# A change to a kernel

A Trainium2 kernel in raw Bass. Each change is traced through the code before it is run; then its result is given, and at the end why.

## The inputs

From the reference program:

~~~python
kernel_name = 'mk_adaln_d1_jaxref_r4_5c3852'
~~~

The reference program's inputs, by name, type and shape:

~~~text
L0_attn_x: float32 [2, 4096, 256]
L0_attn_time_maa_x: float32 [256]
L0_attn_time_maa: float32 [4, 1, 1, 256]
L0_attn_maa_w1: float32 [128, 256]
L0_attn_maa_w2: float32 [4, 32, 256]
L0_attn_decay_w1: float32 [64, 256]
L0_attn_decay_w2: float32 [64, 256]
L0_attn_aaa_w1: float32 [16, 256]
L0_attn_aaa_w2: float32 [16, 256]
L0_attn_kkk_w1: float32 [16, 256]
L0_attn_kkk_w2: float32 [16, 256]
L0_attn_gate_w1: float32 [128, 256]
L0_attn_gate_w2: float32 [128, 256]
L0_attn_ma_w1: float32 [16, 256]
L0_attn_ma_w2: float32 [16, 256]
L0_attn_mk_w1: float32 [16, 256]
L0_attn_mk_w2: float32 [16, 256]
L0_attn_time_decay: float32 [256]
L0_attn_time_faaaa: float32 [256]
L0_attn_time_aaaaa: float32 [256]
L0_attn_time_misc_a: float32 [256]
L0_attn_time_misc_k: float32 [256]
L0_attn_Wr: float32 [256, 256]
L0_attn_Wk: float32 [256, 256]
L0_attn_Wv: float32 [256, 256]
L0_attn_Wo: float32 [256, 256]
L0_attn_ln_w: float32 [256]
L0_attn_ln_b: float32 [256]
L0_ffn_wqkv: float32 [2, 256, 1536]
L0_ffn_q_scale: float32 [2, 64]
L0_ffn_k_scale: float32 [2, 64]
L0_ffn_wo: float32 [2, 512, 256]
L0_ffn_ln_g: float32 [2, 256]
L0_ffn_ln_b: float32 [2, 256]
L0_ffn_w1: float32 [2, 256, 1364]
L0_ffn_b1: float32 [2, 1364]
L0_ffn_w2: float32 [2, 682, 256]
L0_ffn_b2: float32 [2, 256]
L0_c: float32 [2, 256]
L0_wmod: float32 [256, 1536]
~~~

## The kernel

This version passes the check below. Parts that the changes do not touch are left out, as marked.

~~~python
import math
import concourse.bass as bass
from concourse import mybir
from contextlib import ExitStack
F32 = mybir.dt.float32
BF16 = mybir.dt.bfloat16
ALU = mybir.AluOpType
ACT = mybir.ActivationFunctionType
AX = mybir.AxisListType
P = 128
NB = 2
C = 256
CC = C // P
HS = 16
CH = 16
NCH = P // CH
HP = P // HS
QH = 32
HQ = QH // HS
# ... lines 20 to 24 left out
MW = 128
FULL = MT - 1
TAIL = 64
WT = 2 * FULL + 1
START = 2
# ... lines 30 to 37 left out
VECS = ["maa_x", "faaaa", "ln_w", "ln_b", "onerow"]
# ... lines 39 to 47 left out
        self.sem, self.step, self.ahead = sem, step, ahead
    def after(self, unit, back=0):
        return (unit + (self.ahead + 1 - back)) * self.step
def signals(nc, ctx, names, streams, tag, ahead=START):
    out = {}
    for item in names.split():
        name, _, step = item.partition(":")
        made = [Signal(ctx.enter_context(nc.semaphore(f"{tag}_{name}{b}")), int(step or 1), ahead) for b in range(streams)]
        out[name] = made
    return out
# ... lines 58 to 60 left out
        for sem in plain[k::5]:
# ... lines 62 to 81 left out
def setup_stage(nc, persist, a):
    modc, rows, constant = persist["modc"], persist["rows"], persist["const"]
    with ExitStack() as ctx:
        sb = lambda n, s, d=F32: ctx.enter_context(nc.sbuf_tensor(n, s, d))
        sem = lambda n: ctx.enter_context(nc.semaphore(n))
# ... lines 87 to 100 left out
        pr = [ctx.enter_context(nc.psum_tensor(f"prow{k}", [P, 512], F32)) for k in range(2)]
        s_in, s_ex, s_v, s_sc, s_mm, s_rr, s_end = map(sem, ["su_in", "su_ex", "su_v", "su_sc", "su_mm", "su_rr", "su_end"])
        with nc.Block() as block:
# ... lines 104 to 123 left out
            def _(dve):
# ... lines 125 to 137 left out
                for k in range(2):
                    last = nc.vector.tensor_copy(rraw[:, 512 * k:512 * (k + 1)], pr[k][:])
# ... lines 140 to 156 left out
            def _(pe):
# ... lines 158 to 164 left out
                for q, j in enumerate((2, 5)):
                    for b in range(NB):
                        for k in range(CC):
                            last = nc.tensor.matmul(pr[q][:, b * C:(b + 1) * C], scb[:, k, b, :], wmod[:, k, j * C:(j + 1) * C],
                                                    start=(k == 0), stop=(k == CC - 1))
                last.then_inc(s_mm, 1)
def mix_stage(nc, persist, a, T):
# ... lines 172 to 175 left out
    with ExitStack() as ctx:
        one = lambda n, s: ctx.enter_context(nc.sbuf_tensor(n, s, F32))
        sb = lambda n, s: [one(f"{n}{b}", s) for b in range(NB)]
# ... lines 179 to 189 left out
        px, py, k2, rk3 = one("px", [P, NB, C]), one("py", [P, NB, C]), one("k2", [P, NB, C]), one("rk3", [P, NB, C])
# ... lines 191 to 197 left out
        bank = [[ctx.enter_context(nc.psum_tensor(f"mx{n}{b}", [P, 512], F32)) for n in "ABCD"] for b in range(NB)]
        S = signals(nc, ctx, "x_in:16 stats mean_var xn xT h xx lo lot pm01 pm23 tm01 tm23 xm01 xm23 hidden rk_ps v_ps th rk v "
                    "da_ps mm_ps g_ps kk_ps kk abs_z ta tmm g sq norm_ps clamped vT_ps vT log_sig kkn ba a_t q_t bk rk3 rk_ps2 rkv "
                    "bkT_ps bkT bk_cm g_stored:16 cm_stored:16 t_stored:128", NB, "mx")
        B2 = signals(nc, ctx, "ln_var rstd carry exp_z ln_z ln_norm inv_norm px py k2 sig wm ek cum gam gami k3 gl gl_out:16", 1, "mxb")
        B2 = {k_: v_[0] for k_, v_ in B2.items()}
        s_w, s_c = persist["s_mixw"], ctx.enter_context(nc.semaphore("mx_c"))
# ... lines 205 to 210 left out
        vc = lambda name, c: vec[:, VECS.index(name), c:c + 1]
        with nc.Block() as block:
# ... lines 213 to 228 left out
                        sp.wait_ge(S["bkT"][b].sem, S["bkT"][b].after(i))
# ... lines 230 to 253 left out
            def _(dve):
# ... lines 255 to 268 left out
                def mixed(b, i, j):
# ... lines 270 to 273 left out
                    nc.vector.tensor_tensor(tm[b][:, 2 * j:2 * j + 2], bank[b][2 + j][:].rearrange("p (g c t) -> p g c t", g=2, c=CC),
                                            xx[b][:].unsqueeze(1).broadcast_to([P, 2, CC, P]), ALU.mult).then_inc(S[done][b].sem, 1)
# ... lines 276 to 292 left out
                                                   ).then_inc(B2["py"].sem, 1)
                def gated_k(i):
                    dve.wait_ge(B2["py"].sem, B2["py"].after(i))
# ... lines 296 to 394 left out
                for c in range(CC):
                    nc.vector.tensor_scalar(shift_w[:, 0, c], w2("maa1")[:, c], vc("maa_x", c), None, ALU.mult).then_inc(s_c, 1)
# ... lines 397 to 407 left out
            def _(pool):
# ... lines 409 to 422 left out
                def last_decay(i):
                    nc.gpsimd.tensor_copy(gl[:].rearrange("p c b g -> p b g c"), gam[:, :, :, :, CH]).then_inc(B2["gl"].sem, 1)
# ... lines 425 to 442 left out
            def _(act):
# ... lines 444 to 450 left out
                def carry(i):
                    nc.scalar.copy(h[:, :, :, 0], h[:, :, :, P]).then_inc(B2["carry"].sem, 1)
# ... lines 453 to 471 left out
                def copy_rk(b, i):
                    act.wait_ge(S["rk_ps"][b].sem, S["rk_ps"][b].after(i))
                    act.wait_ge(S["q_t"][b].sem, S["q_t"][b].after(i, 1))
                    nc.scalar.copy(rk[:, b].rearrange("p x n -> p (x n)"), bank[b][0][:]).then_inc(S["rk"][b].sem, 1)
                def copy_v(b, i):
                    act.wait_ge(S["v_ps"][b].sem, S["v_ps"][b].after(i))
                    act.wait_ge(S["rkv"][b].sem, S["rkv"][b].after(i, 1))
                    nc.scalar.copy(v[b][:].rearrange("p c t -> p (c t)"), bank[b][2][:, 0:C]).then_inc(S["v"][b].sem, 1)
# ... lines 480 to 489 left out
                def copy_g(b, i):
                    act.wait_ge(S["g_ps"][b].sem, S["g_ps"][b].after(i))
                    act.wait_ge(S["g_stored"][b].sem, S["g_stored"][b].after(i, 1))
                    nc.scalar.copy(gr[b][:, 0].rearrange("p c t -> p (c t)"), bank[b][2][:, C:2 * C]).then_inc(S["g"][b].sem, 1)
# ... lines 494 to 529 left out
                def copy_bkT(b, i):
                    act.wait_ge(S["bkT_ps"][b].sem, S["bkT_ps"][b].after(i))
                    nc.scalar.copy(vt[b][:, :, 1:3].rearrange("t h x g i -> t (x g) h i"),
                                   bank[b][1][:].rearrange("t (q h i) -> t q h i", h=HP, i=HS)).then_inc(S["bkT"][b].sem, 1)
                def copy_cm(b, i):
                    act.wait_ge(S["bk"][b].sem, S["bk"][b].after(i))
                    act.wait_ge(S["cm_stored"][b].sem, S["cm_stored"][b].after(i, 1))
                    nc.scalar.copy(cm[b][:, :, 1].rearrange("p c g y t -> p (g y) c t"),
                                   bk[b][:].rearrange("p g y (c t) -> p (g y) c t", t=CH)).then_inc(S["bk_cm"][b].sem, 1)
# ... lines 539 to 602 left out
            def _(pe):
# ... lines 604 to 629 left out
                def hidden(b, i):
                    pe.wait_ge(S["xm01"][b].sem, S["xm01"][b].after(i))
                    pe.wait_ge(S["bkT"][b].sem, S["bkT"][b].after(i, 1))
# ... lines 633 to 741 left out
def scan_stage(nc, persist, a, T):
    NU = 2 * (T // P)
    UC = NCH // 2
    BG = NB * CC
    LEAD = 4
    const, ident = persist["const"], persist["ident"]
    with ExitStack() as ctx:
# ... lines 749 to 757 stand in the diff
        part = [sb(f"part{k}", [P, UC, 4, BG, CH]) for k in range(2)]
        d_at, d_q = ([sb(f"{n}{k}", [P, 2 * BG, HQ, CH]) for k in range(2)] for n in ("d_at", "d_q"))
        SQ, PAD = CH * CH, CH * CH + CH
        prob, sol = ([sb(f"{n}{k}", [P, PAD]) for k in range(2)] for n in ("prob", "sol"))
        step_, half_ = sb("step", [P, (CH // 2) ** 3]), sb("half", [P, (CH // 2) ** 2])
        causal, headmask, eye = sb("causal", [P, 2, CH]), sb("headmask", [P, HQ]), sb("eye", [P, CH, CH])
        state = [sb(f"state{k}", [P, BG, HS]) for k in range(2)]
        p_sb, sa_sb, s_sum = sb("p", [P, BG, HS]), sb("sa", [P, BG, HS]), sb("ssum", [P, BG, HS])
        y = [sb(f"y{k}", [P, UC, BG, HS]) for k in range(2)]
        dev, ysq = (sb(n, [P, UC * BG, HS]) for n in ("dev", "ysq"))
        yn = sb("yn", [P, NCH, BG, HS])
        mean, mean16, var, lnv, rs = (sb(n, [P, UC * BG]) for n in ("mean", "mean16", "var", "lnv", "rs"))
        ps = lambda n: ctx.enter_context(nc.psum_tensor("sc_" + n, [P, 512], F32))
        P_ps, SA_ps, S_ps = (ps(n) for n in ("P", "SA", "S"))
        Y_ps, AB_ps = ([ps(f"{n}{k}") for k in range(2)] for n in ("Y", "AB"))
        first16 = lambda bank: bank[:, 0:BG * QH].rearrange("p (q r i) -> p q r i", q=BG, i=HS)[:, :, 0, :]
        LATE = LEAD + LEAD * UC
        S = signals(nc, ctx, "bk_x aq ab_ps att_sb", 1, "sc", ahead=LEAD)
        S.update(signals(nc, ctx, "v_c d_at", 1, "sc", ahead=LATE - 1))
# ... lines 777 to 783 stand in the diff
        s_c, s_chain, s_state, s_pass, s_free = (ctx.enter_context(nc.semaphore(n)) for n in
                                                 ("sc_const", "sc_chain", "sc_state0", "sc_pass", "sc_free"))
        s_w = persist["s_w"]
        start_signals(nc, (s_c, s_chain, s_state, s_pass, s_free, s_w), {k_: [v_] for k_, v_ in S.items()}, Hf, Wn)
        chain = [0]
        def shift(w, k, units):
            return w + (k + units) // 2, (k + units) % 2
        def first_chunk(w, k):
            return w * NCH + k * UC
# ... lines 793 to 803 left out
        def exists(w, k, units):
            return not isinstance(w, int) or 2 * w + k + units < NU
        with nc.Block() as block:
            @block.sync
            def _(sp):
                sp.dma_start(causal[:], a["causal"]).then_inc(s_c, 16)
                sp.dma_start(headmask[:], a["headmask"]).then_inc(s_c, 16)
                sp.dma_start(eye[:], a["eye16"][:, 0]).then_inc(s_c, 16)
                def freed(name, n):
                    if not isinstance(n, int) or n >= 0:
                        sp.wait_ge(S[name].sem, S[name].after(n))
                        sp.sem_inc(s_free, 1)
                def load_early(w, k):
                    if not isinstance(w, int) or 2 * w + k >= 2:
                        sp.wait_ge(S["ab_ps"].sem, S["ab_ps"].after(first_chunk(w, k) + UC - 1, 2 * UC))
                        sp.sem_inc(s_free, 1)
# ... lines 820 to 838 stand in the diff
                    sp.dma_start(gl[k][:].rearrange("p c q -> p (c q)"),
                                 a["gl"][bass.ds(w, 1), :, k * UC:(k + 1) * UC].rearrange("o p c b g -> (o p) (c b g)")
                                 ).then_inc(Hf["gl_in"][k].sem, 16)
                def load_part(w, k):
                    sp.wait_ge(Hf["part_out"][k].sem, Hf["part_out"][k].after(w))
                    sp.sem_inc(s_free, 1)
                    for name in ("d_at", "d_q"):
                        freed(name, first_chunk(w, k) - 1 - UC)
                    sp.dma_start(part[k][:, :, 1:4].rearrange("p c z q t -> p c (z q t)"),
                                 a["part"][bass.ds(w * 2 + k, 1)].rearrange("o p (c n) -> (o p) c n", c=UC)
                                 ).then_inc(Hf["part_in"][k].sem, 16)
                def pose(w, k):
                    u = bass.ds(w * 2 + k, 1)
                    sp.wait_ge(S["att_sb"].sem, S["att_sb"].after(first_chunk(w, k) + UC - 1))
                    for c in range(UC):
                        sp.dma_start(a["att"][u, c * BG:(c + 1) * BG].rearrange("o q h m t -> (o h m) q t"), att[k][:, c, 0]
                                     ).then_inc(Hf["att_out"][k].sem, 16)
                    sp.dma_start(a["part"][u].rearrange("o p (c n) -> (o p) c n", c=UC),
                                 att[k][:, :, 1:4].rearrange("p c z q t -> p c (z q t)")
                                 ).then_inc(Hf["part_out"][k].sem, 16)
                def load_problem(w, k):
                    sp.wait_ge(Hf["att_out"][k].sem, Hf["att_out"][k].after(w))
                    sp.wait_ge(Hf["solved"][k].sem, Hf["solved"][k].after(w, 1))
                    sp.dma_start(prob[k][:, 0:SQ], a["att"][bass.ds(w * 2 + k, 1)].rearrange("o q h m t -> (o q h) (m t)")
                                 ).then_inc(Hf["prob_in"][k].sem, 16)
                def store_solution(w, k):
                    sp.wait_ge(Hf["solved"][k].sem, Hf["solved"][k].after(w))
                    sp.dma_start(a["inv"][bass.ds(w * 2 + k, 1)].rearrange("o q h m t -> (o q h) (m t)"), sol[k][:, 0:SQ]
                                 ).then_inc(Hf["inv_out"][k].sem, 16)
                def load_t(w, k):
                    sp.wait_ge(Hf["inv_out"][k].sem, Hf["inv_out"][k].after(w))
                    freed("d_at", first_chunk(w, k) - 1 - UC)
                    for c in range(UC):
                        sp.dma_start(part[k][:, c, 0], a["inv"][bass.ds(w * 2 + k, 1), c * BG:(c + 1) * BG].rearrange("o q h m t -> (o h m) q t")
                                     ).then_inc(Hf["tt_in"][k].sem, 16)
                def store_y(w, heads):
                    sp.wait_ge(Hf["yn"][1].sem, Hf["yn"][1].after(w))
                    for h in heads:
# ... lines 877 to 883 stand in the diff
                load_early(0, 1)
                pose(0, 0)
                load_problem(0, 0)
                load_early(1, 0)
                pose(0, 1)
# ... lines 889 to 892 left out
                load_part(0, 0)
                load_t(0, 0)
                load_early(2, 0)
                load_problem(1, 0)
                pose(1, 1)
# ... lines 898 to 910 stand in the diff
                    if k and len(heads):
                        store_y(w - 1, heads)
                    if exists(w, k, 2):
                        load_late(*shift(w, k, 2))
                    if exists(w, k, 2):
                        store_solution(*shift(w, k, 2))
                    if exists(w, k, LEAD):
                        pose(*shift(w, k, LEAD))
                    if not k and len(heads):
                        store_y(w - 1, heads)
                    if not exists(w, k, LEAD):
# ... lines 922 to 938 left out
            def _(pool):
                def expand(dst, src):
                    return nc.gpsimd.tensor_tensor(dst[:], src.unsqueeze(2).broadcast_to([P, 2 * BG, HQ, CH]),
                                                   headmask[:].unsqueeze(1).unsqueeze(3).broadcast_to([P, 2 * BG, HQ, CH]), ALU.mult)
                def prepare(w, k, c):
                    m = first_chunk(w, k) + c
                    pool.wait_ge(Hf["early_in"][k].sem, Hf["early_in"][k].after(w))
                    pool.wait_ge(S["ab_ps"].sem, S["ab_ps"].after(m, 2))
                    expand(bkx[c % 2], early[k][:, c, 1].rearrange("p b g y t -> p (b g y) t")).then_inc(S["bk_x"].sem, 1)
                def use(w, k, c):
                    n = first_chunk(w, k) + c
                    if c == 0:
# ... lines 951 to 957 stand in the diff
                        prepare(u // 2, u % 2, c)
# ... lines 959 to 970 stand in the diff
                            use(*shift(w, k, 1), c + 2 - UC)
                halfwise(pool, unit)
            @block.tensor
            def _(pe):
                mm = nc.tensor.matmul
# ... lines 976 to 978 left out
                def plane(z):
                    return lambda q: z * BG + q
                def token(x):
                    return lambda q: (q // CC * 2 + x) * CC + q % CC
                def product(c, x):
                    for q in range(BG):
                        for at in tiles:
                            last = mm(AB_ps[c][at, (x * BG + q) * QH:(x * BG + q + 1) * QH],
                                      bkx[c][at, 2 * q + x].rearrange("p h t -> p (h t)"), aq[c][at, q], start=True, stop=True)
                    return last
                def products(m, c):
                    pe.wait_ge(S["bk_x"].sem, S["bk_x"].after(m))
                    pe.wait_ge(S["aq"].sem, S["aq"].after(m))
                    pe.wait_ge(S["att_sb"].sem, S["att_sb"].after(m, 2))
                    pe.sem_inc(s_pass, 1)
# ... lines 994 to 1002 left out
                def value_part(n, c):
                    pe.wait_ge(S["v_c"].sem, S["v_c"].after(n))
                    pe.wait_ge(S["d_at"].sem, S["d_at"].after(n))
                    pe.sem_inc(s_pass, 1)
                    stacked(P_ps, d_at[c], plane(1), vc[c], True, False)
                def chunk(n, c, more, follow):
                    s_in, Y = state[c], Y_ps[c]
                    pe.wait_ge(S["tok_x"].sem, S["tok_x"].after(n))
                    pe.wait_ge(S["s_sb"].sem, S["s_sb"].after(n, 1))
                    pe.sem_inc(s_pass, 1)
# ... lines 1013 to 1015 left out
                    pe.sem_inc(s_pass, 1)
                    stacked(Y, d_q[c], plane(1), vc[c], False, False)
                    pe.wait_ge(S["p_sb"].sem, S["p_sb"].after(n))
                    pe.sem_inc(s_pass, 1)
                    stacked(SA_ps, d_at[c], plane(0), p_sb, True, True).then_inc(S["sa_ps"].sem, 1)
                    stacked(S_ps, bkT[c], token(1), vc[c], True, False)
                    if more:
                        pe.wait_ge(S["bk_x"].sem, S["bk_x"].after(n + LEAD * UC))
                        pe.sem_inc(s_pass, 1)
                        product(c, 0)
                    pe.wait_ge(S["sa_sb"].sem, S["sa_sb"].after(n))
                    pe.sem_inc(s_pass, 1)
                    stacked(S_ps, bkT[c], token(0), sa_sb, False, True).then_inc(S["s_ps"].sem, 1)
                    if more:
                        product(c, 1).then_inc(S["ab_ps"].sem, 1)
                    stacked(Y, d_q[c], plane(0), sa_sb, False, True).then_inc(S["y_ps"].sem, 1)
                    if follow:
                        value_part(n + 1, 1 - c)
                with pe.Fori(0, LEAD * UC // 2) as i:
                    for c in range(2):
                        products(2 * i + c, c)
                pe.wait_ge(s_state, 1)
                value_part(0, 0)
                with pe.Fori(0, (NU - LEAD) * UC // 2) as i:
                    for c in range(2):
                        chunk(2 * i + c, c, True, True)
                with pe.Fori((NU - LEAD) * UC // 2, NU * UC // 2 - 1) as i:
                    for c in range(2):
                        chunk(2 * i + c, c, False, True)
                for c in range(2):
                    chunk(NU * UC - 2 + c, c, False, c == 0)
            @block.scalar
            def _(act):
                def inner(w, k, c):
                    n = first_chunk(w, k) + c
                    if c == 0:
                        act.wait_ge(Hf["part_in"][k].sem, Hf["part_in"][k].after(w))
                    act.wait_ge(S["y_ps"].sem, S["y_ps"].after(n, 2))
                    for h in range(HQ):
                        last = nc.scalar.activation(d_q[c % 2][:, :, h, :], part[k][:, c, 2:4].rearrange("p z q t -> p (z q) t"),
                                                    ACT.Copy, scale=headmask[:, h:h + 1])
                    last.then_inc(S["d_q"].sem, 1)
                def copy_aq(w, k, c):
                    m = first_chunk(w, k) + c
                    act.wait_ge(Hf["early_in"][k].sem, Hf["early_in"][k].after(w))
                    act.wait_ge(S["ab_ps"].sem, S["ab_ps"].after(m, 2))
# ... lines 1062 to 1070 stand in the diff
                def root(w, k):
                    act.wait_ge(Hf["var"][k].sem, Hf["var"][k].after(w))
                    nc.scalar.activation(lnv[:], var[:], ACT.Ln, scale=1.0 / HS, bias=const[:, 3:4]).then_inc(Hf["lnv"][k].sem, 1)
                    act.wait_ge(Hf["lnv"][k].sem, Hf["lnv"][k].after(w))
                    nc.scalar.activation(rs[:], lnv[:], ACT.Exp, scale=-0.5).then_inc(Hf["rs"][k].sem, 1)
                def chunk(w, k, c, follow):
                    n = first_chunk(w, k) + c
                    nxt = (w, k, c + 1) if c < UC - 1 else (*shift(w, k, 1), 0)
                    act.wait_ge(S["p_ps"].sem, S["p_ps"].after(n))
                    act.wait_ge(S["sa_ps"].sem, S["sa_ps"].after(n, 1))
                    nc.scalar.copy(p_sb[:], first16(P_ps)).then_inc(S["p_sb"].sem, 1)
                    if follow:
                        copy_v(*nxt)
                    if c < UC - 1 and exists(w, k, LEAD):
                        copy_aq(*shift(w, k, LEAD), c + 1)
                    if c == UC - 1 and exists(w, k, LEAD + 1):
# ... lines 1087 to 1093 left out
                    act.wait_ge(S["y_ps"].sem, S["y_ps"].after(n, 1))
                    nc.scalar.copy(sa_sb[:], first16(SA_ps)).then_inc(S["sa_sb"].sem, 1)
                    if follow:
                        inner(*nxt)
                    act.wait_ge(S["y_ps"].sem, S["y_ps"].after(n))
# ... lines 1099 to 1101 left out
                    nc.scalar.copy(y[k][:, c], first16(Y_ps[c % 2])).then_inc(S["y_sb"].sem, 1)
# ... lines 1103 to 1110 left out
                def unit(w, k):
                    for c in range(UC):
                        chunk(w, k, c, c < UC - 1 or exists(w, k, 1))
# ... lines 1114 to 1117 left out
            def _(dve):
                dve.wait_ge(s_c, 48)
                nc.vector.memset(state[0][:], 0.0).then_inc(s_state, 1)
                def mask_products(w, k, c):
                    m = first_chunk(w, k) + c
                    dve.wait_ge(S["ab_ps"].sem, S["ab_ps"].after(m))
                    if c == 0:
                        dve.wait_ge(Hf["att_out"][k].sem, Hf["att_out"][k].after(w, 1))
                        dve.wait_ge(Hf["part_out"][k].sem, Hf["part_out"][k].after(w, 1))
                    nc.vector.tensor_tensor(att[k][:, c].rearrange("p (y x) q t -> p y (x q) t", x=2),
# ... lines 1128 to 1143 stand in the diff
                    both = [P, n, n, n]
                    return nc.vector.tensor_tensor(dst.rearrange("p (r t m) -> p r t m", r=n, t=n), lhs.unsqueeze(2).broadcast_to(both),
                                                   rhs.rearrange("p m t -> p t m").unsqueeze(1).broadcast_to(both), ALU.mult)
                def solve(w, k, part_):
                    N, X = prob[k], sol[k]
                    n16, x16 = (t[:, 0:SQ].rearrange("p (r t) -> p r t", t=CH) for t in (N, X))
                    n4, x4, n8, x8 = blocks(N, 4, 4), blocks(X, 4, 4), blocks(N, 2, 8), blocks(X, 2, 8)
                    if part_ == 0:
                        dve.wait_ge(Hf["prob_in"][k].sem, Hf["prob_in"][k].after(w))
                        dve.wait_ge(Hf["inv_out"][k].sem, Hf["inv_out"][k].after(w, 1))
                        nc.vector.tensor_tensor(x16, n16, eye[:], ALU.add).then_inc(s_chain, 1)
                        chain[0] += 1
                        for m in (1, 2):
# ... lines 1157 to 1159 left out
                            nc.vector.tensor_tensor(prod, n4[:, :, m:m + 1, m + 1:4].broadcast_to(both),
                                                    x4[:, :, 0:m, m:m + 1].broadcast_to(both), ALU.mult).then_inc(s_chain, 1)
# ... lines 1162 to 1165 left out
                    if part_ == 1:
                        dve.wait_ge(s_chain, chain[0])
                        for e in range(2):
                            last = cube(step_[:, 64 * e:64 * e + 64], x8[:, e, 0:4, 0:4], n8[:, e, 0:4, 4:8], 4)
                        last.then_inc(s_chain, 1)
# ... lines 1171 to 1175 left out
                        for e in range(2):
                            last = cube(step_[:, 64 * e:64 * e + 64], half_[:, 16 * e:16 * e + 16].rearrange("p (r m) -> p r m", m=4), x8[:, e, 4:8, 4:8], 4)
                        last.then_inc(s_chain, 1)
                        chain[0] += 1
                        dve.wait_ge(s_chain, chain[0])
                        for e in range(2):
                            last = nc.vector.tensor_reduce(x8[:, e, 0:4, 4:8], step_[:, 64 * e:64 * e + 64].rearrange("p (r t m) -> p r t m", r=4, t=4),
                                                           AX.X, ALU.add)
                        last.then_inc(s_chain, 1)
# ... lines 1185 to 1192 left out
                    if part_ == 3:
# ... lines 1194 to 1197 left out
                        nc.vector.tensor_reduce(x16[:, 0:8, 8:16], step_[:].rearrange("p (r t m) -> p r t m", r=8, t=8), AX.X, ALU.add
                                                ).then_inc(Hf["solved"][k].sem, 1)
                        dve.sem_clear(s_chain)
                        chain[0] = 0
                def deviations(w, k):
                    yk = y[k][:].rearrange("p c q i -> p (c q) i")
                    dve.wait_ge(S["y_sb"].sem, S["y_sb"].after(first_chunk(w, k) + UC - 1))
                    nc.vector.tensor_reduce(mean[:], yk, AX.X, ALU.add).then_inc(Hf["sum"][k].sem, 1)
                    dve.wait_ge(Hf["sum"][k].sem, Hf["sum"][k].after(w))
                    nc.vector.tensor_scalar(mean16[:], mean[:], 1.0 / HS, None, ALU.mult).then_inc(Hf["mean"][k].sem, 1)
                    dve.wait_ge(Hf["mean"][k].sem, Hf["mean"][k].after(w))
                    nc.vector.tensor_tensor(dev[:], yk, mean16[:].unsqueeze(2).broadcast_to([P, UC * BG, HS]), ALU.subtract
# ... lines 1210 to 1212 left out
                    nc.vector.tensor_reduce(var[:], ysq[:], AX.X, ALU.add).then_inc(Hf["var"][k].sem, 1)
                def normalised(w, k):
                    dve.wait_ge(Hf["rs"][k].sem, Hf["rs"][k].after(w))
                    dve.wait_ge(y_out.sem, y_out.after(w, 1))
                    nc.vector.tensor_tensor(yn[:, k * UC:(k + 1) * UC].rearrange("p c q i -> p (c q) i"), dev[:],
# ... lines 1218 to 1227 stand in the diff
                    dve.wait_ge(S["s_sb"].sem, S["s_sb"].after(n, 1))
                    nc.vector.tensor_tensor(s_sum[:], first16(S_ps), state[c % 2][:], ALU.add).then_inc(S["s_sum"].sem, 1)
                    dve.wait_ge(S["s_sum"].sem, S["s_sum"].after(n))
                    if c == 0:
                        dve.wait_ge(Hf["gl_in"][k].sem, Hf["gl_in"][k].after(w))
                    nc.vector.tensor_tensor(state[(c + 1) % 2][:], s_sum[:],
                                            gl[k][:, c].unsqueeze(2).broadcast_to([P, BG, HS]),
                                            ALU.mult).then_inc(S["s_sb"].sem, 1)
                    if exists(w, k, LEAD):
                        mask_products(*shift(w, k, LEAD), c)
                    if not (isinstance(w, int) and w == 0 and k == 0):
                        before = shift(w, k, -1)
# ... lines 1240 to 1248 left out
                for c in range(UC):
                    solve(0, 0, c)
                for c in range(UC):
                    mask_products(1, 0, c)
                for c in range(UC):
# ... lines 1254 to 1260 stand in the diff
                halfwise(dve, unit)
                deviations(NU // 2 - 1, 1)
                variances(NU // 2 - 1, 1)
                normalised(NU // 2 - 1, 1)
def gate_stage(nc, persist, a, T):
    NW = T // P
    modc, rows, vec, const, ident = (persist[k] for k in ("modc", "rows", "vec", "const", "ident"))
    with ExitStack() as ctx:
        sb = lambda n, s: [ctx.enter_context(nc.sbuf_tensor(f"ga_{n}{k}", s, F32)) for k in range(2)]
        wo = ctx.enter_context(nc.sbuf_tensor("ga_wo", [P, CC, C], F32))
        wos = [ctx.enter_context(nc.sbuf_tensor(f"ga_wos{b}", [P, CC, C], F32)) for b in range(NB)]
# ... lines 1272 to 1277 left out
        ps = lambda n: [ctx.enter_context(nc.psum_tensor(f"ga_{n}{k}", [P, 512], F32)) for k in range(2)]
        y_ps, o_ps, x_ps = ps("Y"), ps("O"), ps("X")
        w1, lngb, b1c = (persist[k_] for k_ in ("w1", "lngb", "b1c"))
        w1n, b1 = ctx.enter_context(nc.sbuf_tensor("ga_w1n", [P, CC, WT * MW], F32)), ctx.enter_context(nc.sbuf_tensor("ga_b1", [MW, 2, WT], F32))
        b_ps = ctx.enter_context(nc.psum_tensor("ga_B", [P, 512], F32))
        S = signals(nc, ctx, "y_in:16 gr_in:16 x_in:16 yT yl z1 z out_ps xa stats mean_var ln_var rstd xn xT h0 xa_out:16 h0_out:32", 2, "ga")
        s_c, s_ws, s_zero, s_w1, s_b1, s_bias, s_w1s, s_kept = (ctx.enter_context(nc.semaphore(f"ga_{n}"))
# ... lines 1285 to 1287 left out
        def pairs(engine, slot, second_layer=lambda: None):
# ... lines 1289 to 1298 left out
        with nc.Block() as block:
            @block.sync
            def _(sp):
                def load_y(k, i):
                    sp.wait_ge(S["yT"][k].sem, S["yT"][k].after(i, 1))
                    sp.dma_start(yt[k][:].rearrange("p b n -> p (b n)"),
                                 a["y_tok"][bass.ds(i * 2 + k, 1)].rearrange("o t c b g h i -> (o c) t (b g h i)")).then_inc(S["y_in"][k].sem, 16)
# ... lines 1306 to 1309 left out
                def load_x(k, i):
                    sp.wait_ge(S["xa"][k].sem, S["xa"][k].after(i, 1))
                    sp.dma_start(xt[k][:], a["x"][:, bass.ds((i * 2 + k) * P, P), :].rearrange("b p n -> p b n")).then_inc(S["x_in"][k].sem, 16)
                def store_xa(k, i):
                    sp.wait_ge(S["xa"][k].sem, S["xa"][k].after(i))
                    sp.dma_start(a["xa"][:, bass.ds((i * 2 + k) * P, P), :].rearrange("b p n -> p b n"), xa[k][:]).then_inc(S["xa_out"][k].sem, 16)
# ... lines 1316 to 1395 left out
            def _(dve):
# ... lines 1397 to 1434 left out
                for b in range(NB):
                    last = nc.vector.tensor_tensor(wos[b][:], wo[:], rows[:, b * C:(b + 1) * C].unsqueeze(1).broadcast_to([P, CC, C]), ALU.mult)
                last.then_inc(s_ws, 1)
# ... lines 1438 to 1442 left out
                def second_weights():
                    dve.wait_ge(s_bias, 2)
                    nc.vector.tensor_tensor(b1c[:, 1], b_ps[:, WT:2 * WT], b1[:, 1], ALU.add)
                    for k in range(CC):
                        last = nc.vector.tensor_scalar(w1n[:, k], w1n[:, k], lngb[:, 1, 0, k:k + 1], None, ALU.mult)
                    last.then_inc(s_w1s, 1)
                pairs(dve, slot, second_weights)
            @block.tensor
            def _(pe):
# ... lines 1452 to 1482 left out
                def biases(l, w):
                    for m in range(WT):
                        for k in range(CC):
                            last = nc.tensor.matmul(b_ps[:, l * WT + m:l * WT + m + 1], w[:, k, m * MW:(m + 1) * MW], lngb[:, l, 1, k:k + 1],
                                                    start=(k == 0), stop=(k == CC - 1))
                    last.then_inc(s_bias, 1)
# ... lines 1489 to 1494 left out
def local_stage(nc, persist, a, T):
# ... lines 1496 to 1500 left out
    with ExitStack() as ctx:
# ... lines 1502 to 1521 left out
        bank = [[ctx.enter_context(nc.psum_tensor(f"l{n}{s}", [P, 512], F32)) for n in "ABCD"] for s in range(NB)]
        sems = {n: ctx.enter_context(nc.semaphore(f"l_{n}")) for n in ("wm", "set", "prep", "zero", "free", "wqkv", "wo", "w1", "w2")}
        R = signals(nc, ctx, "tab", 1, "lr")
        S = signals(nc, ctx, "q_ps k_ps v_ps qsq ksq v_sb ss_q ss clamped ln_n rn rq8 kn qm qr k12 kr qT_ps kT_ps qT kT "
                    "mask0 wo_ps carry x1 x1_sum mean_ps dev dsq dsq_sum var_ps ln_v rstd hn w2_ps hout "
                    "out:16", 2, "l")
# ... lines 1528 to 1532 left out
        I = [signals(nc, ctx, "h_in:8 rot_in:8", 2, f"li{w}_") for w in range(2)]
# ... lines 1534 to 1563 left out
        with nc.Block() as block:
            @block.sync
            def _(sp):
                def load_h(s, u, w, l):
# ... lines 1568 to 1571 left out
                    sp.sem_inc(sems["free"], 1)
                    sp.dma_start(hT[s][w][:], (a["h1"] if l else a["h0"])[s, :, :, bass.ds(v * P, P + 1)]).then_inc(I[w]["h_in"][s].sem, 16)
                def load_rot(u, w, l):
                    sp.wait_ge(tab_made.sem, tab_made.after(u, 2))
                    sp.sem_inc(sems["free"], 1)
                    sp.dma_start(rot[w][:], a["rotary"][bass.ds((u - l * NW) * P, P)]).then_inc(I[w]["rot_in"][0].sem, 16)
                def load_xa(s, u):
                    v = u - NW
                    sp.wait_ge(Z["outt"][s].sem, Z["outt"][s].after(v, 1))
                    sp.sem_inc(sems["free"], 1)
                    sp.dma_start(xat[s][:], a["xa"][s, bass.ds(v * P, P), :]).then_inc(Z["xa_in"][s].sem, 16)
                def store(s, u, l):
                    v = u - l * NW
                    if l:
                        sp.wait_ge(Z["outt"][s].sem, Z["outt"][s].after(v))
                        sp.sem_inc(sems["free"], 1)
                        sp.dma_start(a["out"][s, bass.ds(v * P, P), :], outt[s][:]).then_inc(S["out"][s].sem, 16)
                    else:
                        sp.wait_ge(S["hout"][s].sem, S["hout"][s].after(u))
                        sp.sem_inc(sems["free"], 1)
                        sp.dma_start(a["h1"][s, :, :, bass.ds(u * P + 1, P)], hout[s][:]).then_inc(S["out"][s].sem, 16)
# ... lines 1593 to 1625 left out
                def last(s, u, w):
# ... lines 1627 to 1632 left out
            def _(pool):
# ... lines 1634 to 1668 left out
                def scale(s, u):
# ... lines 1670 to 1672 left out
                    tt(hn[s][:], dev[s][:], rstd[s][:].unsqueeze(1).broadcast_to([P, CC, P]), ALU.mult).then_inc(S["hn"][s].sem, 1)
# ... lines 1674 to 1708 left out
                def last(s, u, w):
# ... lines 1710 to 1715 left out
            def _(dve):
# ... lines 1717 to 1743 left out
                def norm_k(s, u):
                    dve.wait_ge(S["rn"][s].sem, S["rn"][s].after(u))
                    dve.wait_ge(S["kr"][s].sem, S["kr"][s].after(u, 1))
                    tt(kn[s][:], bank[s][1][:].rearrange("p (h d) -> p h d", h=HEADS),
                       rn[s][:, HEADS:].unsqueeze(2).broadcast_to([P, HEADS, DH]), ALU.mult).then_inc(S["kn"][s].sem, 1)
# ... lines 1749 to 1836 left out
                def first():
                    dve.wait_ge(sems["wm"], 16)
                    dve.wait_ge(sems["set"], 1)
                    for s in range(NB):
                        nc.vector.tensor_copy(mask[s][0][:, 0, :], wm[:, P:2 * P])
                        last = nc.vector.tensor_copy(mask[s][1][:].rearrange("p x n -> p (x n)"), wm[:])
# ... lines 1843 to 1895 left out
                def last(s, u, w):
# ... lines 1897 to 1924 left out
            def _(act):
# ... lines 1926 to 2032 left out
                def last(s, u, w):
# ... lines 2034 to 2040 left out
            def _(pe):
# ... lines 2042 to 2205 left out
                def last(s, u, w):
# ... lines 2207 to 2214 left out
def run_stages(nc, a, T, stages=("setup", "mix", "scan", "gate", "local")):
    with ExitStack() as ctx:
        sb = lambda n, s: ctx.enter_context(nc.sbuf_tensor(n, s, F32))
# ... lines 2218 to 2274 left out
    before, own = np.where(kx < q, neg, 0), np.where(kx > q, neg, 0)
# ... lines 2276 to 2324 left out
~~~

## The check

Each version is built for the chip and then run in the instruction-level simulator with its race detector on. The run must end, and the outputs must be finite and agree with the reference within bounds. A version can fail by a data race, a semaphore race, a deadlock, NaN or inf, wrong values, a read of memory that it has not written, or a refusal by the build. The simulator fills memory that was never written with NaN and refuses most reads of bytes that still belong to an earlier tile.

## Change 1, to the kernel above

~~~diff
--- before.py
+++ after.py
@@ -749,9 +749,8 @@
         sb = lambda n, s: ctx.enter_context(nc.sbuf_tensor("sc_" + n, s, F32))
         early = [sb(f"early{k}", [P, UC, 2, NB, CC, 2, CH]) for k in range(2)]
         late = [sb(f"late{k}", [P, UC, NB, CC, 2, CH]) for k in range(2)]
-        tok = [sb(f"tok{k}", [P, UC, NB, 2, CC, HS]) for k in range(2)]
+        tok = [sb(f"tok{k}", [P, UC, NB, 3, CC, HS]) for k in range(2)]
         gl = [sb(f"gl{k}", [P, UC, BG]) for k in range(2)]
-        v = [sb(f"v{k}", [P, UC, BG, HS]) for k in range(2)]
         bkx, aqx, bkT = ([sb(f"{n}{c}", [P, 2 * BG, HQ, CH]) for c in range(2)] for n in ("bkx", "aqx", "bkT"))
         aq, vc = [sb(f"aq{k}", [P, BG, 2 * CH]) for k in range(2)], [sb(f"vc{k}", [P, BG, HS]) for k in range(2)]
         att = [sb(f"att{k}", [P, UC, 4, BG, CH]) for k in range(2)]
@@ -777,7 +776,7 @@
         S.update(signals(nc, ctx, "tok_x d_q p_ps p_sb sa_ps sa_sb s_ps s_sum y_ps y_sb", 1, "sc", ahead=LATE))
         S.update(signals(nc, ctx, "s_sb", 1, "sc", ahead=LATE + 1))
         S = {k_: v_[0] for k_, v_ in S.items()}
-        Hf = signals(nc, ctx, "early_in:16 v_in:16 late_in:32 gl_in:16 part_in:16 tt_in:64 att_out:64 part_out:16 prob_in:16 solved inv_out:16 "
+        Hf = signals(nc, ctx, "early_in:16 late_in:32 gl_in:16 part_in:16 tt_in:64 att_out:64 part_out:16 prob_in:16 solved inv_out:16 "
                      "sum mean dev ysq var lnv rs yn", 2, "sh")
         Wn = signals(nc, ctx, "y_out:128", 1, "sw")
         y_out = Wn["y_out"][0]
@@ -820,19 +819,14 @@
                     sp.dma_start(early[k][:].rearrange("p c x b g y t -> p (c x b g y t)"),
                                  a["cm"][bass.ds(w, 1), :, k * UC:(k + 1) * UC].rearrange("o p c x b g y t -> (o p) (c x b g y t)")
                                  ).then_inc(Hf["early_in"][k].sem, 16)
-                def load_v(w, k):
-                    sp.wait_ge(S["v_c"].sem, S["v_c"].after(first_chunk(w, k) + UC - 1, 2 * UC))
-                    sp.sem_inc(s_free, 1)
-                    sp.dma_start(v[k][:].rearrange("p c (b g) i -> p (c b) (g i)", b=NB),
-                                 a["tok"][bass.ds(w, 1), :, k * UC:(k + 1) * UC, :, 0].rearrange("o p c b g i -> (o p) (c b) (g i)")
-                                 ).then_inc(Hf["v_in"][k].sem, 16)
                 def load_late(w, k):
                     freed("tok_x", first_chunk(w, k) - 1 - UC)
                     sp.dma_start(late[k][:].rearrange("p c b g y t -> p c (b g y t)"),
                                  a["cm"][bass.ds(w, 1), :, k * UC:(k + 1) * UC, 0].rearrange("o p c b g y t -> (o p) c (b g y t)")
                                  ).then_inc(Hf["late_in"][k].sem, 16)
-                    sp.dma_start(tok[k][:].rearrange("p c b x g i -> p (c b) (x g i)"),
-                                 a["tok"][bass.ds(w, 1), :, k * UC:(k + 1) * UC, :, 1:3].rearrange("o p c b x g i -> (o p) (c b) (x g i)")
+                    freed("v_c", first_chunk(w, k) - 1 - UC)
+                    sp.dma_start(tok[k][:].rearrange("p c b x g i -> p (c b x g i)"),
+                                 a["tok"][bass.ds(w, 1), :, k * UC:(k + 1) * UC].rearrange("o p c b x g i -> (o p) (c b x g i)")
                                  ).then_inc(Hf["late_in"][k].sem, 16)
                 def load_gl(w, k):
                     freed("s_sb", first_chunk(w, k) - 1 - UC)
@@ -877,7 +871,6 @@
                         sp.dma_start(a["y_tok"][bass.ds(w, 1), :, :, :, :, h].rearrange("o t c b g i -> (o t) (c b g) i"),
                                      yn[h * CH:(h + 1) * CH].rearrange("t c q i -> t (c q) i")).then_inc(y_out.sem, 16)
                 load_early(0, 0)
-                load_v(0, 0)
                 load_late(0, 0)
                 load_late(0, 1)
                 load_gl(0, 0)
@@ -898,13 +891,13 @@
                 store_solution(0, 1)
                 def unit(w, k):
                     heads = (range(HP // 2, HP) if k else range(HP // 2)) if not isinstance(w, int) or w > 0 else range(0)
+                    if exists(w, k, 1):
+                        n1 = shift(w, k, 1)
+                        load_t(*n1)
+                        load_part(*n1)
                     if exists(w, k, LEAD + 1):
                         load_early(*shift(w, k, LEAD + 1))
                     if exists(w, k, 1):
-                        n1 = shift(w, k, 1)
-                        load_v(*n1)
-                        load_part(*n1)
-                        load_t(*n1)
                         load_gl(*n1)
                     if exists(w, k, 3):
                         load_problem(*shift(w, k, 3))
@@ -951,7 +944,20 @@
                         pool.wait_ge(Hf["late_in"][k].sem, Hf["late_in"][k].after(w))
                     pool.wait_ge(S["y_ps"].sem, S["y_ps"].after(n, 2))
                     expand(aqx[c % 2], late[k][:, c].rearrange("p b g y t -> p (b g y) t"))
-                    expand(bkT[c % 2], tok[k][:, c].rearrange("p b x g i -> p (b x g) i")).then_inc(S["tok_x"].sem, 1)
+                    nc.gpsimd.tensor_tensor(bkT[c % 2][:].rearrange("p (b n) h i -> p b n h i", b=NB)[:, 0],
+                                            tok[k][:, c, 0, 1:3].rearrange("p x g i -> p (x g) i").unsqueeze(2).broadcast_to([P, BG, HQ, HS]),
+                                            headmask[:].unsqueeze(1).unsqueeze(3).broadcast_to([P, BG, HQ, HS]), ALU.mult)
+                    nc.gpsimd.tensor_tensor(bkT[c % 2][:].rearrange("p (b n) h i -> p b n h i", b=NB)[:, 1],
+                                            tok[k][:, c, 1, 1:3].rearrange("p x g i -> p (x g) i").unsqueeze(2).broadcast_to([P, BG, HQ, HS]),
+                                            headmask[:].unsqueeze(1).unsqueeze(3).broadcast_to([P, BG, HQ, HS]), ALU.mult
+                                            ).then_inc(S["tok_x"].sem, 1)
+                def diagonals(w, k, c):
+                    n = first_chunk(w, k) + c
+                    if c == 0:
+                        pool.wait_ge(Hf["part_in"][k].sem, Hf["part_in"][k].after(w))
+                        pool.wait_ge(Hf["tt_in"][k].sem, Hf["tt_in"][k].after(w))
+                    pool.wait_ge(S["y_ps"].sem, S["y_ps"].after(n, 2))
+                    expand(d_at[c % 2], part[k][:, c, 0:2].rearrange("p z q t -> p (z q) t")).then_inc(S["d_at"].sem, 1)
                 pool.wait_ge(s_c, 48)
                 for u in range(LEAD):
                     for c in range(UC):
@@ -959,12 +965,17 @@
                 prepare(LEAD // 2, 0, 0)
                 use(0, 0, 0)
                 use(0, 0, 1)
+                diagonals(0, 0, 0)
                 def unit(w, k):
                     for c in range(UC):
                         if c < UC - 1 and exists(w, k, LEAD):
                             prepare(*shift(w, k, LEAD), c + 1)
                         if c == UC - 1 and exists(w, k, LEAD + 1):
                             prepare(*shift(w, k, LEAD + 1), 0)
+                        if c < UC - 1:
+                            diagonals(w, k, c + 1)
+                        elif exists(w, k, 1):
+                            diagonals(*shift(w, k, 1), 0)
                         if c + 2 < UC:
                             use(w, k, c + 2)
                         elif exists(w, k, 1):
@@ -1062,9 +1073,9 @@
                     nc.scalar.copy(aq[c % 2][:], bg(early[k][:, c, 0].rearrange("p b g y t -> p b g (y t)"))).then_inc(S["aq"].sem, 1)
                 def copy_v(w, k, c):
                     n = first_chunk(w, k) + c
-                    act.wait_ge(Hf["v_in"][k].sem, Hf["v_in"][k].after(w))
+                    act.wait_ge(Hf["late_in"][k].sem, Hf["late_in"][k].after(w))
                     act.wait_ge(S["y_ps"].sem, S["y_ps"].after(n, 2))
-                    nc.scalar.copy(vc[c % 2][:], v[k][:, c]).then_inc(S["v_c"].sem, 1)
+                    nc.scalar.copy(vc[c % 2][:].rearrange("p (b g) i -> p b (g i)", b=NB), tok[k][:, c, :, 0].rearrange("p b g i -> p b (g i)")).then_inc(S["v_c"].sem, 1)
                 def squares(w, k):
                     act.wait_ge(Hf["dev"][k].sem, Hf["dev"][k].after(w))
                     nc.scalar.activation(ysq[:], dev[:], ACT.Square).then_inc(Hf["ysq"][k].sem, 1)
@@ -1128,16 +1139,6 @@
                                             AB_ps[c % 2][:, 0:2 * BG * QH].rearrange("p (n y t) -> p y n t", y=2, t=CH),
                                             causal[:].unsqueeze(2).broadcast_to([P, 2, 2 * BG, CH]),
                                             ALU.mult).then_inc(S["att_sb"].sem, 1)
-                def diagonals(w, k, c):
-                    n = first_chunk(w, k) + c
-                    if c == 0:
-                        dve.wait_ge(Hf["part_in"][k].sem, Hf["part_in"][k].after(w))
-                        dve.wait_ge(Hf["tt_in"][k].sem, Hf["tt_in"][k].after(w))
-                    dve.wait_ge(S["y_ps"].sem, S["y_ps"].after(n, 2))
-                    nc.vector.tensor_tensor(d_at[c % 2][:], part[k][:, c, 0:2].rearrange("p z q t -> p (z q) t").unsqueeze(2)
-                                            .broadcast_to([P, 2 * BG, HQ, CH]),
-                                            headmask[:].unsqueeze(1).unsqueeze(3).broadcast_to([P, 2 * BG, HQ, CH]), ALU.mult
-                                            ).then_inc(S["d_at"].sem, 1)
                 def blocks(t, n, size):
                     return t[:].rearrange("p (d m) -> p d m", d=n)[:, :, 0:size * CH].rearrange("p d (r t) -> p d r t", t=CH)
                 def cube(dst, lhs, rhs, n):
@@ -1218,10 +1219,6 @@
                                             rs[:].unsqueeze(2).broadcast_to([P, UC * BG, HS]), ALU.mult).then_inc(Hf["yn"][k].sem, 1)
                 def chunk(w, k, c):
                     n = first_chunk(w, k) + c
-                    if c < UC - 1:
-                        diagonals(w, k, c + 1)
-                    elif exists(w, k, 1):
-                        diagonals(*shift(w, k, 1), 0)
                     if exists(w, k, 2):
                         solve(*shift(w, k, 2), c)
                     dve.wait_ge(S["s_ps"].sem, S["s_ps"].after(n))
@@ -1254,7 +1251,6 @@
                     solve(0, 1, c)
                 for c in range(UC):
                     mask_products(1, 1, c)
-                diagonals(0, 0, 0)
                 def unit(w, k):
                     for c in range(UC):
                         chunk(w, k, c)
~~~

### Trace

1. Hunks in order.
- `tok[k]` grows from 2 to 3 planes and `v[k]` disappears.
- `Hf` loses `v_in`.
- `load_v` goes. `load_late` now adds `freed("v_c", ...)` and loads all planes of `a["tok"]`.
- The prologue loses `load_v(0, 0)`.
- SP `unit` issues `load_t`, `load_part`, `load_early`, `load_gl`; before, `load_early` came first and `load_part` preceded `load_t`.
- Pool `use` writes `bkT` in two instructions.
- `diagonals` moves from DVE to Pool: its definition, its first call and its calls in `unit`.
- ACT `copy_v` waits on `late_in` and reads `tok[k][:, c, :, 0]`.

2. Shapes and space. UC = 4, BG = 4, CC = 2, HQ = 2. `tok[k]` goes from 4·2·2·2·16·4 = 2048 bytes to 3072, and `v[k]` was 4·4·16·4 = 1024, so SBUF use is unchanged. In `use`, `bkT[c % 2]` is [P, 8, 2, 16]; split by b it gives [P, 4, 2, 16] halves. The source `tok[k][:, c, 0, 1:3]` is [P, 2, 2, 16]; x steps 32 and g steps 16, so `(x g)` merges to 4 rows. Row b·4 + x·2 + g is the old order and matches `token`, `(q // CC * 2 + x) * CC + q % CC`. In `copy_v`, both views are [P, 2, 32], row b·2 + g as before.

3. Does the DMA still see the right DRAM planes? The old slices `:, 0` and `1:3` cover planes 0 to 2, and the new destination has 3. The declaration of `a["tok"]` is left out. Mix's `vt[b][:, :, 1:3]` fits three planes, and no printed line contradicts it.

4. Can `tok[k]` be overwritten too early? `load_late(1, 0)` is issued in unit (0,0): first chunk 8, so it waits `tok_x` and `v_c` of 8 − 1 − 4 = 3. Chunk 3 is the last of (0,0), the previous user of `tok[0]`. Pool's reads of planes 1:3 end with `tok_x`, and ACT's reads of plane 0 end with `v_c`. The tok DMA follows both waits in SP order. The late DMA follows only `tok_x`, and `late` is read only by Pool, before that increment. For (0,0) and (0,1) the index is −5 or −1, so `freed` skips. Both readers are covered.

5. `late_in` now has two waiters, Pool and ACT. The late DMA of (1,0) can add to `late_in[0]` before ACT has run its wait for (0,0) at chunk 3, since `use(0, 0, 3)` does not follow `copy_v(0, 0, 3)`. Can that later increment stand in for a missing earlier one? The target is (0 + 3)·32 = 96. Before `tok_x` of chunk 3, Pool passed `pool.wait_ge(Hf["late_in"][k].sem, Hf["late_in"][k].after(w))` under `c == 0`, so all 96 were already there. That wait leads through `tok_x` to the new DMA. A later increment only lifts a value already at the target. The second half of the next 32 additionally waits on `v_c`. The ACT wait is thus met by one set of increments only.

6. Pool `diagonals`: bytes. `expand(d_at[c % 2], part[k][:, c, 0:2]...)` has [P, 8, 16] as source, [P, 8, 2, 16] as output and the same mask product as on DVE. All operands are SBUF, legal on Pool; no partition crosses. Waits carried over: `part_in`, `tt_in` at c == 0, and `y_ps.after(n, 2)`. PE reads `d_at[c]` in `value_part(n)` and in the `SA_ps` product, both before `y_ps(n)`; the write for n + 2 waits on `y_ps(n)`. The Trainium skill's TensorE page says matmuls complete in program order, so that wait covers the reads.

7. `load_t` before `load_part`: `load_t` writes plane 0 of `part[k]`, read only by `diagonals`, and waits on `d_at`. `load_part` writes planes 1:4 after `d_at` and `d_q`. Planes are disjoint, and the DRAM sources `inv` and `part` carry their own waits, `inv_out` and `part_out`. The swap exposes nothing.

8. Pool order against PE. In chunk n Pool does `prepare(n+17)`, `diagonals(n+1)`, `use(n+2)`, waiting for `ab_ps(n+15)`, `y_ps(n−1)` and `y_ps(n)`. PE chunk n needs `bk_x(n+16)` from Pool's chunk n − 1, `tok_x(n)` from chunk n − 2 and `d_at(n)` from chunk n − 1. At n = 0 these are `prepare(2, 0, 0)`, `use(0, 0, 0)` and `diagonals(0, 0, 0)`, all before the loop. The tail `value_part(n + 1)` needs `diagonals(n+1)`, which waits only on `y_ps(n−1)`. Every dependence points back. The last unit skips `diagonals(*shift(w, k, 1), 0)`, and PE's last chunk has `follow` false.

9. Can Pool block at the unit edge? At c = 3 of unit u it needs `part_in` and `tt_in` of u + 1. SP issues those first in unit u, needing `d_at` and `d_q` of the previous unit's last chunk and the solution stored in SP unit u − 1. In unit (0,0), `load_t(0, 1)` follows `store_solution(0, 1)`. In the prologue `diagonals(0, 0, 0)` waits on `load_t(0, 0)`, fed by `solve(0, 0, c)` on DVE. The products behind it were prepared by Pool earlier, and `load_early(2, 0)` waits for `ab_ps` of 16 + 3 − 8 = 11. The omitted SP lines cannot be checked, but the printed chain has no loop.

10. Does `freed("v_c", ...)` stall SP? In unit u it waits for the copy in ACT's next-to-last chunk, behind `y_ps` two chunks back and `late_in(u)`, loaded earlier. DVE's `solve(u+2)` needs `load_problem`, issued in SP unit u − 1; `gl` of u + 1 goes out before. `store_solution(u+2)` is wanted only by the next unit's `load_t`. SP always resumes.

11. Waits removed from DVE: `part_in`, `tt_in`, `y_ps(n−1)`. Did another DVE write lean on them? `state[(c + 1) % 2]` was last read by PE in chunk n − 1; `s_ps(n)` comes from a later PE instruction. `mask_products` has `ab_ps`, `att_out` and `part_out`; `solve` has `prob_in`, `inv_out` and `s_chain`. The printed `deviations` waits on `y_sb`. None used the removed waits for their own bytes.

12. Weighing: no printed line leads to a fault. The riskiest new access is ACT's read of plane 0 of `tok` against the reload two units on. `freed("v_c", first_chunk(w, k) - 1 - UC)` closes it, and Pool's earlier full `late_in` wait keeps the shared semaphore unambiguous. The remaining doubt is how strictly the detector treats that unordered later increment. The version is expected to pass.

Verdict before the run: it passes the check (chance of passing: 80 in 100).

### Result

The version failed with a data race.

~~~text
PsumBankConflict: PSUM bank conflict (core 0): PE WRITE(sc_AB0) and the earlier DVE READ(sc_AB0) both use PSUM bank 5, partitions 0-31, and nothing orders them: the earlier instruction is DVE instruction #1291 and engine PE is only synchronized with DVE instructions through #1290.
Prior Instruction I-4839 : DVE TensorTensor wait:S[sc_ab_ps0]>=19 out=[dt.float32@sc_att1_set+512:[[1024, 128], [1, 256]]] in=[dt.float32@sc_AB0_set:[[512, 128], [16, 2], [32, 8], [1, 16]], dt.float32@sc_causal_set:[[32, 128], [16, 2], [0, 8], [1, 16]]] op=AluOpType.mult  update:S[sc_att_sb0]++1
Current Instruction I-3070 :  PE Matmult out=[dt.float32@sc_AB0_set:[[512, 32], [1, 32]]] in=[dt.float32@sc_aq0_set:[[128, 32], [1, 32]], dt.float32@sc_bkx0_set:[[256, 32], [1, 32]]] start_tensor_calc=True stop_tensor_calc=True tile_size=(32, 32) tile_position=(0, 0) 
~~~

## Trying a fix

The message pairs a PE write of `AB_ps[0]` with DVE's earlier mask read, unordered. The read waits `sc_ab_ps0` >= 19; `after(m)` is m + 5, so m = 14, block c = 2 of `att[1]`. The writer is likely `product(0, 0)` of `chunk(0)`, for m = 16. `products` waits `att_sb` two back, so product 15 proves only mask 13. `chunk` has no such wait. From n = 1, `s_sb(n - 1)` follows mask n + 14 on DVE; at n = 0 there is no such increment. Formerly DVE's `diagonals(0, 0, 0)` followed all prologue masks, and `value_part(0, 0)` waited on its `d_at`. Moving that call to Pool removed the edge. The repair must put masks 14 and 15 before chunk 0. One wait before `value_part(0, 0)` suffices, since later chunks have `s_sb`.

~~~diff
--- before.py
+++ after.py
@@ -1047,4 +1047,5 @@
                         products(2 * i + c, c)
                 pe.wait_ge(s_state, 1)
+                pe.wait_ge(S["att_sb"].sem, S["att_sb"].after(LEAD * UC - 1))
                 value_part(0, 0)
                 with pe.Fori(0, (NU - LEAD) * UC // 2) as i:
~~~

The new wait needs count 20, reached by mask 15, so masks 14 and 15 are both over before chunk 0 writes `AB_ps[0]`. DVE's prologue masks depend on products already issued, not on chunk 0, so no loop of waits arises. Further `att_sb` increments follow in DVE order. The wait adds no count to any semaphore. The remaining risk is another edge that DVE's `d_at` carried through an omitted line; the printed buffers have their own waits. Chance of passing: 84 in 100.

The patched version passed the check.

The run confirms that the one `att_sb` wait removes the race; the patched version was not run on a chip. It cures the fault at its source and keeps the whole change. "The repair must put masks 14 and 15 before chunk 0" asks one too many: mask 14 suffices, as `s_sb(0)` covers mask 15. The surplus order is the one that `d_at` gave before the change. A wait beside `bk_x` under `if more:` is another place.

## Why change 1 failed

The rule comes from the message: a PE write to a PSUM bank must be ordered after an earlier DVE read of that bank on the same partitions. In `chunk`, the `bk_x` wait shows only that PE finished the older product, not that DVE read it; before the change, DVE's own issue order made `d_at` vouch for the read. The PSUM page of the Trainium skill says a TensorE write overlapping a VectorE read in one bank and quadrant raises an error and spoils data, so a chip is exposed if they overlap (not run).

The trace in hindsight. Step 11 stopped short. Its sentence "None used the removed waits for their own bytes." holds, but it checked which DVE writes leaned on DVE's removed waits, not which PE instructions leaned on the increment that left DVE. Step 6 likewise took `S["d_at"]` to guard only `d_at`'s bytes, and step 8 listed what PE chunk n needs without an `att_sb` term.

The printed code showed it. `products` has `pe.wait_ge(S["att_sb"].sem, S["att_sb"].after(m, 2))`, while `chunk` writes the same `AB_ps` banks without one. Asking in each trip what stands in for that wait, the first trip included, finds the gap that the patched version fills.

Step 12's "no printed line leads to a fault" was therefore false. It put the remaining doubt on `late_in`; the message does not concern that semaphore, and the patched version passes with its waits unchanged. Two side remarks were too narrow, without bearing on the fault. Step 8's "waits only on `y_ps(n−1)`" leaves out `part_in` and `tt_in` at c == 0, which step 9 takes up. Step 10's "wanted only by the next unit's `load_t`" leaves out `solve(u+4)`, which waits on the same `inv_out`.

To carry over. When an instruction and its semaphore increment move to another engine, list every waiter on that semaphore and check, first trip included, which earlier work of the old engine that wait also covered, above all reads of a PSUM bank that the waiter then rewrites.
